# A change to a kernel

A Trainium2 kernel in raw Bass. Each change is traced through the code before it is run; then its result is given, and at the end why.

## The inputs

The reference program's inputs, by name, type and shape:

~~~text
L0_attn_x: float32 [8, 512, 128]
L0_attn_wq: float32 [128, 128]
L0_attn_bq: float32 [128]
L0_attn_wk: float32 [128, 128]
L0_attn_bk: float32 [128]
L0_attn_wv: float32 [128, 128]
L0_attn_bv: float32 [128]
L0_attn_wp: float32 [128, 128]
L0_attn_bp: float32 [128]
L0_ffn_weight: float32 [128, 128]
L0_ffn_bias: float32 [128]
~~~

## The kernel

This version passes the check below. Parts that the changes do not touch are left out, as marked.

~~~python
from contextlib import ExitStack
import numpy as np
import concourse.bass as bass
from concourse import mybir
F32 = mybir.dt.float32
F32R = mybir.dt.float32r
BF16 = mybir.dt.bfloat16
U32 = mybir.dt.uint32
ALU = mybir.AluOpType
ACT = mybir.ActivationFunctionType
X = mybir.AxisListType.X
P = 128
# ... lines 13 to 15 left out
LN_EPS = 1e-5
N_HEAD = 16
MAGIC = 1.5 * 2.0 ** 20
# ... lines 19 to 25 stand in the diff
    NP = H // 2
    NG = H // 4
    SLOTS = 10
    NB = C // BLOCK
    VW = 32
# ... lines 31 to 33 left out
    with ExitStack() as ctx:
        def sb(name, shape, dt=F32):
            return ctx.enter_context(nc.sbuf_tensor(name, shape, dt))
        def ps(name, shape):
            return ctx.enter_context(nc.psum_tensor(name, shape, F32))
        def sem(name):
            return ctx.enter_context(nc.semaphore(name))
        tab = sb("tab", [P, 2 * T + 2 * P])
        cos, sin = tab[:, 0:T], tab[:, T:2 * T]
        ident = tab[:, 2 * T:2 * T + P]
# ... lines 44 to 51 stand in the diff
        half4 = sb("half4", [P, NT])
# ... lines 53 to 60 stand in the diff
        qs = [sb(f"qs{i}", [P, NP, T], F32R) for i in range(2)]
        ks = [sb(f"ks{i}", [P, NP, 2, T], F32R) for i in range(2)]
        val = [sb(f"val{i}", [P, NT, H, VW]) for i in range(2)]
        negmax = sb("negmax", [P, 2, 2, 2, NT])
        maxrow = sb("maxrow", [16, 2, P], F32R)
        prob = [sb(f"prob{i}", [P, SLOTS, T]) for i in range(2)]
# ... lines 67 to 85 left out
        x2 = sb("x2", [P, NT, P])
        max_ps = [ps(f"max_ps{i}", [P, T]) for i in range(3)]
        exp_ps = [ps(f"exp_ps{i}", [P, T]) for i in range(2)]
        val_ps = ps("val_ps", [P, T])
# ... lines 90 to 96 stand in the diff
        parts_out = [sem("q_parts_out"), sem("k_parts_out")]
        q_stacked = sem("q_stacked")
        k_stacked = sem("k_stacked")
        maxrow_in = sem("maxrow_in")
        stored = sem("stored")
        cleared_stacks = sem("cleared_stacks")
        ones_set = sem("ones_set")
        constants_set = sem("constants_set")
        masks_cast = sem("masks_cast")
# ... lines 106 to 111 stand in the diff
        max_full = sem("max_full")
        max_done = sem("max_done")
        exp_full = sem("exp_full")
# ... lines 115 to 142 left out
        nmr2_done = sem("nmr2_done")
        x2_done = sem("x2_done")
        block = ctx.enter_context(nc.Block())
        x_tiles = x.rearrange("b (i p) c -> b p i c", p=P)
        out_tiles = out.rearrange("b (i p) c -> b p i c", p=P)
        EXP_SCALE = float(np.float32(1.0 / np.sqrt(D)))
# ... lines 149 to 172 stand in the diff
            return not is_at(b, B - 2, B - 1)
        def misc_order(b):
            first, last = is_at(b, 0), is_at(b, B - 1)
            order = []
            for (g, k), what in MISC:
                if what in FRONT and not has_front(b) or last and (what == "v" or what == "max" and g == NG - 1):
                    continue
                if what == "linear" and is_at(b, 1):
                    continue
                if first and (what in BACK or what == "y" and g == 0):
                    if what == "y_back":
                        order.append(((g, k), "weights"))
                    continue
                order.append(((g, k), what))
            return order
# ... lines 188 to 196 stand in the diff
            def emptied(self, eng):
                eng.wait_ge(self.free, self.before + 1)
# ... lines 199 to 226 stand in the diff
                sp.dma_start(qs[par][64 * s + 32:64 * s + 33, 2 * g:2 * g + 2, :].bitcast(F32),
                             maxrow[8 * s:8 * s + 8, g % 2, :].bitcast(F32)).then_inc(maxrow_in, 16)
        def load_residual(sp, b):
            if not (is_at(b, 0)):
                sp.wait_ge(mv1_done, b)
# ... lines 232 to 243 stand in the diff
                if isinstance(f, int) and f < 2:
                    sp.wait_ge(cleared_stacks, 3 * (f + 1))
                else:
                    sp.wait_ge(exp_full, NG * SLOTS * (f - 1))
            sp.wait_ge(parts_out[which], PARTS_OUT[which] * (f + 1))
            for s in range(2):
                for r in range(2):
                    rows = slice(64 * s + 16 * r, 64 * s + 16 * r + 16)
                    part = r if which == 0 else 0
                    src = dram[part:part + 2, :, NP * s:NP * s + NP, :].rearrange("r d p t -> (r d) p t")
                    if which == 0:
                        sp.dma_start(qs[par][rows, :, :].bitcast(F32), src).then_inc(q_stacked, 16)
                    else:
                        sp.dma_start(ks[par][rows, :, s, :].bitcast(F32), src).then_inc(k_stacked, 16)
                if which == 0:
                    m = 64 * s + 32
                    sp.dma_start(qs[par][m:m + 1, :, :].bitcast(F32),
                                 ks[par][m + 8:m + 9, :, s, :].bitcast(F32)).then_inc(q_stacked, 16)
        def stack_ones(sp, par):
            sp.wait_ge(ones_set, 1)
# ... lines 264 to 306 stand in the diff
                body(i, 0)
                body(i + 1, 1)
            body(B - 2, 0)
            body(B - 1, 1)
# ... lines 311 to 317 stand in the diff
                use.take(pe)
# ... lines 319 to 331 stand in the diff
                    last = nc.tensor.matmul(use.ps[:, i * P:(i + 1) * P], source[:, i * P:(i + 1) * P],
                                            weights, start=True, stop=True)
                last.then_inc(use.full, 1)
# ... lines 335 to 340 stand in the diff
                if not (isinstance(n, int) and n < ago):
                    pe.wait_ge(max_done, n - ago + 1)
                if u < 4:
                    parts = [(u, 3, 0)]
                    diagonal, mask = bank[:, 3 * P:T], causal_bf[:, 0, :]
# ... lines 346 to 360 left out
            def softmax_bank(b, g, k, par):
                n = NG * SLOTS * b + SLOTS * g + k
                if k == 0:
                    pe.wait_ge(maxrow_in, 32 * (NG * b + g + 1))
# ... lines 365 to 372 left out
                for c, j, at in parts:
                    p, s = head(g, c)
                    last = nc.tensor.matmul(exp_ps[k % 2][:, at:at + T - j * P],
                                            ks[par][:, p, s, j * P:(j + 1) * P],
                                            qs[par][:, p, j * P:T], start=True, stop=True)
                last.then_inc(exp_full, 1)
            def value_part(b, g, j, par):
# ... lines 380 to 383 left out
                for c in range(4):
# ... lines 385 to 392 left out
                    last = nc.tensor.matmul(val_ps[32 * c:32 * c + VW, j * P:T],
                                            val[par][:, j, 4 * g + c, :], pr, start=j == 0, stop=j == 2,
                                            skip_group_check=True)
                if j == 2:
                    last.then_inc(val_full, 1)
            def turn_max(b, g, use):
                pe.wait_ge(max_done, SLOTS * (NG * b + g + 1))
                use.take(pe)
                nc.tensor.transpose(use.ps[0:16, 0:P], negmax[:, g % 2, :, :, :].rearrange("p s q i -> p (s q i)"),
                                    ident).then_inc(use.full, 1)
            def turn_y(b, g, use):
                pe.wait_ge(y_copied, NG * b + g + 1)
# ... lines 405 to 414 left out
            def linear(use, turned):
                turned.emptied(pe)
                token_rows(use, backT, fwT[:, :])
            def turn_weights(use):
                pe.wait_ge(fw_step, 12)
# ... lines 420 to 439 stand in the diff
                first = is_at(b, 0)
                order = dict(misc_order(b))
                for g in range(NG):
                    for k in range(SLOTS):
# ... lines 444 to 448 left out
                        if k in (0, 2, 4, 6) and not (first and g == 0):
# ... lines 450 to 452 left out
                            else:
                                value_part(b, g - 1, j, par)
                        what = order.get((g, k))
                        if what == "max":
                            turn_max(*((b, g + 1) if g < NG - 1 else (b + 1, 0)), misc_use(b, what, g))
# ... lines 458 to 469 stand in the diff
                            turn_y_back(misc_use(b, "y_back"), misc_use(b, "y", 0))
                        if what == "project":
                            project_out(misc_use(b, "project"), misc_use(b, "y_back"))
                        if what == "xd":
# ... lines 474 to 489 left out
            turn_xd(B - 1, TAIL["xd"])
            linear(TAIL["linear"], TAIL["xd"])
        @block.scalar
        def _(act):
# ... lines 494 to 503 stand in the diff
                use.filled(act)
                if not (is_at(b, 0) and g == 0):
                    act.wait_ge(maxrow_in, 32 * n)
                nc.scalar.activation(maxrow[:, g % 2, :], use.ps[0:16, 0:P], ACT.Copy).then_inc(use.free, 1)
            def exponentials(b, g, k):
                n = NG * SLOTS * b + SLOTS * g + k
                act.wait_ge(exp_full, n + 1)
                if k == 0 and not (is_at(b, 0) and g < 2):
                    act.wait_ge(val_full, NG * b + g - 1)
                nc.scalar.activation(prob[g % 2][:, k, :], exp_ps[k % 2][:, :], ACT.Exp,
                                     scale=EXP_SCALE).then_inc(exp_done, 1)
            def copy_y(b, g):
                n = NG * b + g
                act.wait_ge(val_full, n + 1)
                nc.scalar.activation(y_raw[:, g % 2, :], val_ps[:, :], ACT.Copy).then_inc(y_copied, 1)
            def norm(b, which, h, i, ready, done):
                if i == 0:
                    act.wait_ge(ready, b + 1)
                one = nc.scalar.activation(h[:, i, :], h[:, i, :], ACT.Identity,
                                           bias=nmr[:, which, i:i + 1], scale=rstd[:, which, i:i + 1])
                if i == NT - 1:
                    one.then_inc(done, 1)
            act.dma_start(tab[:, 2 * T:], tables[:, 2 * T:]).then_inc(first_in, 16)
# ... lines 527 to 541 stand in the diff
                    for k in range(SLOTS):
                        exponentials(b, g, k)
                        if order.get((g, k)) == "max":
                            if g < NG - 1:
                                max_rows(b, g + 1, misc_use(b, "max", g))
                            else:
                                max_rows(b + 1, 0, misc_use(b, "max", g))
# ... lines 549 to 556 stand in the diff
                                split_hi(b + 2, 1)
                        if is_at(b, 0):
                            if (g, k) == ACT_AT["y_back"]:
                                copy_misc(misc_use(b, "y_back"), fwT[:, :], P)
# ... lines 561 to 582 left out
            copy_misc(TAIL["xd"], backT[:, :])
            for i in range(NT):
                norm(B - 1, 1, x2, i, nmr2_done, x2_done)
        @block.vector
# ... lines 587 to 604 stand in the diff
                V.tensor_tensor(val[par][:, :, :, 0:D],
                                use.ps[:, :].rearrange("p (i h d) -> p i h d", i=NT, d=D), bias,
                                ALU.add).then_inc(use.free, 1)
            def row_maxima(b, g, u):
                dve.wait_ge(max_full, SLOTS * NG * b + SLOTS * g + u + 1)
                bank, _ = max_bank(g, u)
# ... lines 611 to 613 left out
                if u < 4:
                    p, h = u // 2, u % 2
                    reduce(nm[:, h, p, 3:4], bank[:, :]).then_inc(max_done, 1)
                elif u < 8:
                    p, h = (u - 4) // 2, u % 2
                    reduce(nm[:, h, p, 2:3], bank[:, 0:3 * P])
                    reduce(nm[:, h, p, 0:1], bank[:, 3 * P:T]).then_inc(max_done, 1)
# ... lines 621 to 623 left out
            def norm_y(b, g, use):
                use.filled(dve)
                src = use.ps[:, :].rearrange("p (i c w) -> p i c w", i=NT, w=VW)
                V.reciprocal(rden[:, :, :], src[:, :, :, D]).then_inc(rden_set, 1)
                dve.wait_ge(rden_set, NG * b + g + 1)
                r = rden[:, :, :].rearrange("p i (c a) -> p i c a", a=1).broadcast_to([P, NT, 4, D])
                V.tensor_tensor(y_tok[:, :, 4 * g:4 * g + 4, :], src[:, :, :, 0:D], r, ALU.mult)\
                    .then_inc(use.free, 1)
# ... lines 632 to 639 stand in the diff
                use.emptied(dve)
                for i in range(NT):
                    last = V.bn_stats(stats[:, which, i, :], h[:, i, :])
                last.then_inc(st_done, 1)
            def moments(b, which, st_done, mv_done):
                ready = b + 1
                if not isinstance(b, int):
                    dve.reg_mov(ready_reg, ready)
                    ready = dve.snap(ready_reg)
                dve.wait_ge(first_in, 16)
                dve.wait_ge(st_done, ready)
                for i in range(NT):
                    last = V.bn_aggr(mv[:, which, i, :], stats[:, which, i, :])
                last.then_inc(mv_done, 1)
            def shift(b, which, rstd_done, done):
                dve.wait_ge(rstd_done, b + 1)
                V.scalar_tensor_tensor(nmr[:, which, :], mv[:, which, :, 0], -1.0, rstd[:, which, :],
                                       ALU.mult, ALU.mult).then_inc(done, 1)
            def block_scales(b):
# ... lines 659 to 665 left out
                V.reciprocal(mxi[:, :], mxs[:, :]).then_inc(mxi_done, 1)
            def binades(b):
# ... lines 668 to 670 left out
            def magic(b):
# ... lines 672 to 675 left out
            def lower(b):
# ... lines 677 to 679 left out
            def quantize_weights():
# ... lines 681 to 695 left out
                step(9, V.scalar_tensor_tensor(o, m, MAGIC_ODD, a, ALU.mult, ALU.add))
                step(10, V.scalar_tensor_tensor(o, m, -MAGIC_ODD, o, ALU.mult, ALU.add))
                step(11, V.tensor_tensor(o, o, r, ALU.min))
                step(12, V.tensor_tensor(o, o, spread(scl), ALU.mult))
# ... lines 700 to 711 stand in the diff
            for u in range(SLOTS):
                row_maxima(0, 1, u)
            def body(b, par):
                first, last = is_at(b, 0), is_at(b, B - 1)
                order = dict(misc_order(b))
                for g in range(NG):
                    for k in range(SLOTS):
                        if g < 2:
                            row_maxima(b, g + 2, k)
                        elif not last:
                            row_maxima(b + 1, g - 2, k)
# ... lines 723 to 731 stand in the diff
                            add_residual(b - 1, misc_use(b, "project"), x1, x_res, xb_done)
                        if what == "linear":
                            add_residual(b - 2, misc_use(b, "linear"), x2, x1_bias, x1b_done)
# ... lines 735 to 777 left out
            row_stats(B - 1, TAIL["linear"], 1, x2, st2_done)
            moments(B - 1, 1, st2_done, mv2_done)
            shift(B - 1, 1, rstd2_done, nmr2_done)
        @block.gpsimd
# ... lines 782 to 796 stand in the diff
                if not isinstance(n, int):
                    gp.reg_mov(ready_reg, ready)
                    ready = gp.snap(ready_reg)
                gp.wait_ge(masks_cast, 3)
                gp.wait_ge(exp_done, ready)
                pr = prob[g % 2]
                if m < 2:
                    at, pattern = pr[:, 2 * m:2 * m + 2, 0:P], [[0, 2], [1, P]]
                elif m < 4:
                    at, pattern = pr[:, 2 * m:2 * m + 2, 0:2 * P], [[0, 2], [0, 2], [1, P]]
                else:
                    at = pr[:, 8:10, :].rearrange("p j (w c) -> p (j w) c", c=2 * P)[:, :, 0:P]
# ... lines 809 to 811 left out
            def bias_residual(b):
                gp.wait_ge(res_loaded, 16 * (b + 1))
                if not (is_at(b, 0)):
                    gp.wait_ge(mv1_done, b)
                bias = brow[:, 1, :].rearrange("p (a c) -> p a c", a=1).broadcast_to([P, NT, P])
                G.tensor_tensor(x_res[:, :, :], x_res[:, :, :], bias, ALU.add).then_inc(xb_done, 1)
            def deviation(b, which, ready, mid, done):
                gp.wait_ge(ready, b + 1)
                G.tensor_tensor(vpe[:, which, :], mv[:, which, :, 1], eps4[:, :], ALU.add).then_inc(mid, 1)
                gp.wait_ge(mid, b + 1)
                G.tensor_tensor(rstd[:, which, :], vpe[:, which, :], half4[:, :], ALU.pow).then_inc(done, 1)
            def over_scales(b):
                gp.wait_ge(mxi_done, b + 1)
                inv = mxi[:, :].rearrange("p (n a) -> p n a", a=1).broadcast_to([P, NT * NB, BLOCK])
                G.tensor_tensor(xq[:, :, :], x1[:, :, :].rearrange("p i (n c) -> p (i n) c", c=BLOCK), inv,
                                ALU.mult).then_inc(xq_done, 1)
            def bias_x1(b):
                gp.wait_ge(x1_done, b + 1)
                if not (is_at(b, 0)):
                    gp.wait_ge(mv2_done, b)
                bias = brow[:, 2, :].rearrange("p (a c) -> p a c", a=1).broadcast_to([P, NT, P])
                G.tensor_tensor(x1_bias[:, :, :], x1[:, :, :], bias, ALU.add).then_inc(x1b_done, 1)
            def round_add(b, odd):
                gp.wait_ge(mag_done, b + 1)
                G.tensor_tensor(rnd[:, odd, :, :], xq[:, :, :], mag[:, odd, :, :], ALU.add).then_inc(add_done, 1)
            def round_sub(b, odd):
                gp.wait_ge(add_done, 2 * b + 1 + odd)
                G.tensor_tensor(rnd[:, odd, :, :], rnd[:, odd, :, :], mag[:, odd, :, :], ALU.subtract)\
                    .then_inc(rnd_done if odd else even_done, 1)
            def dequantize(b):
                gp.wait_ge(min_done, b + 1)
                s = mxs[:, :].rearrange("p (n a) -> p n a", a=1).broadcast_to([P, NT * NB, BLOCK])
                G.tensor_tensor(rnd[:, 1, :, :], rnd[:, 0, :, :], s, ALU.mult).then_inc(xd_done, 1)
            G.memset(qs[0][:, :, :].bitcast(F32), 0.0).then_inc(cleared_stacks, 1)
# ... lines 846 to 852 stand in the diff
            gp.wait_ge(first_in, 16 * N_FIRST)
# ... lines 854 to 867 stand in the diff
            def body(b, par):
                for g in range(NG):
                    for k in range(SLOTS):
                        if k % 2 == 1:
# ... lines 872 to 884 stand in the diff
                            if (g, k) == POOL_AT["deviation1"]:
                                deviation(b - 1, 0, mv1_done, vpe1_done, rstd1_done)
                            if (g, k) == POOL_AT["over_scales"]:
                                over_scales(b - 1)
# ... lines 889 to 920 left out
def constants(T, C):
    D = C // N_HEAD
    half = D // 2
    i = np.arange(half, dtype=np.float32)
# ... lines 925 to 933 stand in the diff
def kernel(L0_attn_x, L0_attn_wq, L0_attn_bq, L0_attn_wk, L0_attn_bk, L0_attn_wv, L0_attn_bv, L0_attn_wp,
           L0_attn_bp, L0_ffn_weight, L0_ffn_bias):
    import concourse.bacc as bacc
    from concourse.bass_utils import run_bass_kernel_spmd
# ... lines 938 to 954 stand in the diff
           for n, a in arrays.items()]
    out = nc.dram_tensor("y", (B, T, C), F32, kind="ExternalOutput").ap()
    build_layer(nc, *aps, out)
    r = run_bass_kernel_spmd(nc, [arrays], core_ids=[0])
    return r.results[0]["y"]
~~~

## The check

Each version is built for the chip and then run in the instruction-level simulator with its race detector on. The run must end, and the outputs must be finite and agree with the reference within bounds. A version can fail by a data race, a semaphore race, a deadlock, NaN or inf, wrong values, a read of memory that it has not written, or a refusal by the build. The simulator fills memory that was never written with NaN and refuses most reads of bytes that still belong to an earlier tile. The race detector takes semaphore waits and drains, with what follows from them, as order. Queue order serves between TensorE's matmuls and transposes, except in the row-tile case below; on another engine it does not order a compute instruction's write after an earlier compute instruction's read, whatever the distance. It also counts as data races, when nothing orders them, two engines on one PSUM bank and 32-partition quadrant, reads included; two matmuls from different row tiles of one tiling mode into one bank and quadrant; and two Pool instructions in which different Q7 cores both read or both write the same 16 partitions, the cores being counted from each operand's start partition. A wait on an engine's compute instruction covers its earlier compute instructions. Most reads of SBUF or PSUM bytes last written under another tensor's name are refused, padding included.

## Change 1, to the kernel above

~~~diff
--- before.py
+++ after.py
@@ -19,7 +19,7 @@
 MAGIC_ODD = MAGIC + 0.125
 EXPONENT_BITS = 0x7F800000
 NEG = -3.0e38
-def build_layer(nc, x, proj_wT, ffn_w, bias_cols, bias_rows, tables, out):
+def build_layer(nc, x, xT_in, proj_wT, ffn_w, bias_cols, bias_rows, tables, out):
     B, T, C = x.shape
     H, D = N_HEAD, C // N_HEAD
     NT = T // P
@@ -44,8 +44,8 @@
         causal = tab[:, 2 * T + P:2 * T + 2 * P]
         ident_bf = sb("ident_bf", [P, P], BF16)
         causal_bf = sb("causal_bf", [P, 2, P], BF16)
-        wT = sb("wT", [P, 6, P])
-        WQ, WQS, WK, WKS, WV, WO = range(6)
+        wT = sb("wT", [P, 4, P])
+        WQ, WK, WV, WO = range(4)
         bcol = sb("bcol", [P, 4])
         brow = sb("brow", [P, 3, P])
         eps4 = sb("eps4", [P, NT])
@@ -53,8 +53,7 @@
         fw = sb("fw", [P, NB, BLOCK])
         fw_s = sb("fw_s", [P, 4, NB])
         fwT = sb("fwT", [P, P])
-        x_in = sb("x_in", [P, NT, P])
-        xT = sb("xT", [P, T])
+        xT = [sb(f"xT{i}", [P, T]) for i in range(2)]
         rot_a = sb("rot_a", [P, 2, T])
         rot_b = sb("rot_b", [P, 2, T])
         part_hi = sb("part_hi", [P, 2, T], F32R)
@@ -90,7 +89,7 @@
         misc_ps = [ps(f"misc{i}", [P, T]) for i in range(2)]
         first_in = sem("first_in")
         const_in = sem("const_in")
-        ones_in = sem("ones_in")
+        ones_in = [sem(f"ones_in{i}") for i in range(2)]
         fw_in = sem("fw_in")
         x_loaded = sem("x_loaded")
         res_loaded = sem("res_loaded")
@@ -106,6 +105,8 @@
         fw_step = sem("fw_step")
         misc_full = [sem(f"misc_full{i}") for i in range(2)]
         misc_free = [sem(f"misc_free{i}") for i in range(2)]
+        swapped = sem("swapped")
+        sine_done = sem("sine_done")
         rotated = sem("rotated")
         hi_done = sem("hi_done")
         lo_done = sem("lo_done")
@@ -149,24 +150,24 @@
         N_FIRST, N_CONST = 3, 3
         PARTS_OUT = (16 * 3, 16 * 2)
         Q_STACKED, K_STACKED = 16 * 6, 16 * 4
-        MISC = [((0, 1), "linear"), ((0, 3), "max"), ((0, 7), "v"), ((0, 9), "y"),
-                ((1, 1), "y_back"), ((1, 3), "max"), ((1, 5), "project"), ((1, 7), "xT"), ((1, 9), "y"),
-                ((2, 1), "q"), ((2, 3), "max"), ((2, 5), "q_swap"), ((2, 7), "k"), ((2, 9), "y"),
-                ((3, 1), "k_swap"), ((3, 3), "max"), ((3, 8), "xd"), ((3, 9), "y")]
-        ACT_AT = {"y_back": (1, 1), "xT": (1, 8), "q_hi": (2, 9), "k_hi": (3, 5), "xd": (3, 8),
-                  "norm1": [(2, 0), (2, 1), (2, 2), (2, 3)], "norm2": [(0, 8), (0, 9), (1, 0), (1, 2)]}
-        DVE_AT = {"stats2": (0, 3), "moments2": (0, 4), "shift2": (0, 8),
-                  "stats1": (1, 6), "moments1": (1, 7), "shift1": (2, 0), "block_scales": (2, 4),
-                  "binades": (2, 6), "magic": (2, 8), "lower": (3, 4)}
-        POOL_AT = {"deviation2": (0, 6), "bias1": (1, 2), "deviation1": (1, 8), "over_scales": (2, 4),
-                   "q_sum": (2, 6), "add_even": (2, 8), "add_odd": (2, 9), "sub_even": (3, 0),
-                   "sub_odd": (3, 2), "q_lo": (3, 3), "k_sum": (3, 4), "dequantize": (3, 5),
-                   "k_lo": (3, 6), "bias2": (3, 8)}
-        FRONT = ["xT", "q", "q_swap", "k", "k_swap"]
+        MISC = [((0, 1), "linear"), ((0, 3), "max"), ((0, 5), "q"), ((0, 7), "v"), ((0, 9), "y"),
+                ((1, 1), "y_back"), ((1, 3), "max"), ((1, 5), "project"), ((1, 7), "k"), ((1, 9), "y"),
+                ((2, 3), "max"), ((2, 9), "y"),
+                ((3, 3), "max"), ((3, 8), "xd"), ((3, 9), "y")]
+        ACT_AT = {"q_swap": (0, 5), "k_swap": (1, 7), "y_back": (1, 1), "q_hi": (1, 4), "k_hi": (2, 5),
+                  "xd": (3, 8), "norm1": [(2, 0), (2, 1), (2, 2), (2, 3)],
+                  "norm2": [(0, 8), (0, 9), (1, 0), (1, 2)]}
+        DVE_AT = {"stats2": (0, 3), "moments2": (0, 4), "q_cos": (0, 6), "q_sin": (0, 7),
+                  "shift2": (0, 8), "stats1": (1, 6), "moments1": (1, 7), "k_cos": (1, 8),
+                  "k_sin": (2, 1), "shift1": (2, 0), "block_scales": (2, 4), "binades": (2, 6),
+                  "magic": (2, 8), "lower": (3, 3)}
+        POOL_AT = {"deviation2": (0, 6), "q_sum": (1, 0), "bias1": (1, 2), "q_lo": (1, 6),
+                   "deviation1": (1, 8), "k_sum": (2, 2), "over_scales": (2, 4), "k_lo": (2, 6),
+                   "add_even": (2, 8), "add_odd": (2, 9), "sub_even": (3, 0), "sub_odd": (3, 2),
+                   "dequantize": (3, 4), "bias2": (3, 6)}
+        FRONT = ["q", "k"]
         BACK = ["y_back", "project", "xd", "linear"]
-        N_BEFORE = 2 * len(FRONT) + 2
         FIRST_LOOPED, END_LOOPED = 2, B - 3
-        assert len(MISC) % 2 == 0
         def is_at(b, *ns):
             return isinstance(b, int) and b in ns
         def has_front(b):
@@ -188,9 +189,9 @@
         def place(what, g=None):
             return [at for at, w in MISC if w == what and g in (None, at[0])][0]
         class Use:
-            def __init__(self, at, batches=0):
+            def __init__(self, at, before):
                 self.bank, self.ps = at % 2, misc_ps[at % 2]
-                self.before = at // 2 + batches * (len(MISC) // 2)
+                self.before = at // 2 + before[at % 2]
                 self.full, self.free = misc_full[self.bank], misc_free[self.bank]
             def filled(self, eng):
                 eng.wait_ge(self.full, self.before + 1)
@@ -199,28 +200,28 @@
             def take(self, eng):
                 if not (isinstance(self.before, int) and self.before == 0):
                     eng.wait_ge(self.free, self.before)
+        BEFORE = {what: Use(i, (0, 0)) for i, what in enumerate(["q0", "k0", "v", "q1", "k1", "max"])}
+        def uses_before(b):
+            counts = [len(BEFORE)] + [len(misc_order(a)) for a in range(b)]
+            return [sum((n + 1 - bank) // 2 for n in counts) for bank in range(2)]
         def misc_use(b, what, g=None):
-            at = [w if p == place(what, g) else None for p, w in misc_order(b)]
-            at = [i for i, w in enumerate(at) if w is not None][0]
+            at = [place_at for place_at, _ in misc_order(b)].index(place(what, g))
             if isinstance(b, int):
-                return Use(N_BEFORE + sum(len(misc_order(a)) for a in range(b)) + at)
-            looped = N_BEFORE + sum(len(misc_order(a)) for a in range(FIRST_LOOPED))
-            return Use(looped + at, b - FIRST_LOOPED)
-        N_ALL = N_BEFORE + sum(len(misc_order(b)) for b in range(B))
-        TAIL = {what: Use(N_ALL + i)
+                return Use(at, uses_before(b))
+            looped = uses_before(FIRST_LOOPED)
+            return Use(at, [looped[bank] + (b - FIRST_LOOPED) * ((len(MISC) + 1 - bank) // 2) for bank in range(2)])
+        TAIL = {what: Use(i, uses_before(B))
                 for i, what in enumerate(["linear_before", "y", "y_back", "project", "xd", "linear"])}
-        BEFORE = [{what: Use(6 * f + i) for i, what in enumerate(FRONT)} for f in range(2)]
-        BEFORE_V, BEFORE_MAX = Use(5), Use(N_BEFORE - 1)
         def max_bank(g, u):
             m = SLOTS * (g % 2) + u
             before = [j for j in range(m - 2 * SLOTS, m) if (j % (2 * SLOTS)) % 3 == m % 3][-1]
             return max_ps[m % 3], m - before
         def head(g, c):
             return 2 * g + c // 2, c % 2
-        def load_x(sp, f, use=None):
-            if use is not None:
-                use.filled(sp)
-            sp.dma_start(x_in[:, :, :], x_tiles[f]).then_inc(x_loaded, 16)
+        def load_x(sp, f, par, use):
+            use.filled(sp)
+            sp.wait_ge(ones_set, 1)
+            sp.dma_start(xT[par][:, :], xT_in[f]).then_inc(x_loaded, 16)
         def send_max_rows(sp, b, g, use, par):
             use.emptied(sp)
             for s in range(2):
@@ -232,12 +233,12 @@
             sp.dma_start(x_res[:, :, :], x_tiles[b]).then_inc(res_loaded, 16)
         def write_parts(sp, f, which):
             dram = (q_dram, k_dram)[which]
-            if is_at(f, 1):
-                sp.wait_ge((q_stacked, k_stacked)[which], (Q_STACKED, K_STACKED)[which])
+            if not is_at(f, 0):
+                sp.wait_ge((q_stacked, k_stacked)[which], (Q_STACKED, K_STACKED)[which] * f)
             sp.wait_ge(lo_done, 2 * f + 1 + which)
             for part, src in enumerate((part_hi[:, which, :].bitcast(F32), rot_b[:, which, :],
                                         part_hi[:, which, :].bitcast(F32))[:3 - which]):
-                sp.dma_start(dram[part].rearrange("d h t -> h d t"), src).then_inc(parts_out[which], 16)
+                sp.dma_start(dram[part].rearrange("d h t -> (d h) t"), src).then_inc(parts_out[which], 16)
         def stack(sp, f, par, which):
             dram = (q_dram, k_dram)[which]
             if which == 0:
@@ -264,43 +265,43 @@
             sp.wait_ge(cleared_stacks, 3 * (par + 1))
             for s in range(2):
                 m = 64 * s + 32
-                sp.dma_start(ks[par][m:m + 1, :, s, :].bitcast(F32), prob[0][0:NP, 0, :]).then_inc(ones_in, 16)
+                sp.dma_start(ks[par][m:m + 1, :, s, :].bitcast(F32), prob[0][0:NP, 0, :]).then_inc(ones_in[par], 16)
         def store(sp, b):
             sp.wait_ge(x2_done, b + 1)
             sp.dma_start(out_tiles[b], x2[:, :, :]).then_inc(stored, 16)
         @block.sync
         def _(sp):
-            load_x(sp, 0)
+            sp.dma_start(xT[0][:, :], xT_in[0]).then_inc(first_in, 16)
             sp.dma_start(wT[:, :, :], proj_wT).then_inc(first_in, 16)
             sp.dma_start(tab[:, 0:2 * T], tables[:, 0:2 * T]).then_inc(const_in, 16)
-            load_x(sp, 1, BEFORE[0]["xT"])
+            sp.dma_start(xT[1][:, :], xT_in[1]).then_inc(x_loaded, 16)
             write_parts(sp, 0, 0)
             stack(sp, 0, 0, 0)
+            stack_ones(sp, 0)
             write_parts(sp, 1, 0)
-            stack_ones(sp, 0)
             write_parts(sp, 1, 1)
             stack_ones(sp, 1)
-            send_max_rows(sp, 0, 0, BEFORE_MAX, 0)
+            send_max_rows(sp, 0, 0, BEFORE["max"], 0)
             def body(b, par):
+                if has_front(b):
+                    load_x(sp, b + 2, par, BEFORE["v"] if is_at(b, 0) else misc_use(b - 1, "v"))
                 if not is_at(b, B - 1):
                     stack(sp, b + 1, 1 - par, 0)
                 send_max_rows(sp, b, 1, misc_use(b, "max", 0), par)
                 if not is_at(b, 0):
                     load_residual(sp, b - 1)
-                if has_front(b):
-                    load_x(sp, b + 2, misc_use(b - 1, "xT") if not is_at(b, 0) else BEFORE[1]["xT"])
                 if not is_at(b, B - 1):
                     stack(sp, b + 1, 1 - par, 1)
                 send_max_rows(sp, b, 2, misc_use(b, "max", 1), par)
+                if has_front(b):
+                    write_parts(sp, b + 2, 0)
                 if not is_at(b, 0, 1):
                     store(sp, b - 2)
                 send_max_rows(sp, b, 3, misc_use(b, "max", 2), par)
                 if has_front(b):
-                    write_parts(sp, b + 2, 0)
+                    write_parts(sp, b + 2, 1)
                 if not is_at(b, B - 1):
                     send_max_rows(sp, b + 1, 0, misc_use(b, "max", 3), 1 - par)
-                if has_front(b):
-                    write_parts(sp, b + 2, 1)
             body(0, 0)
             body(1, 1)
             with sp.Fori(FIRST_LOOPED, END_LOOPED, 2) as i:
@@ -311,7 +312,15 @@
             load_residual(sp, B - 1)
             store(sp, B - 2)
             store(sp, B - 1)
-            sp.wait_ge(stored, 16 * B)
+            sp.wait_ge(stored, 16 * B + 1)
+        def rotate_sum(eng, f, which):
+            eng.wait_ge(sine_done, 2 * f + 1 + which)
+            eng.tensor_tensor(rot_a[:, which, :], rot_a[:, which, :], rot_b[:, which, :], ALU.add)\
+                .then_inc(rotated, 1)
+        def split_lo(eng, f, which):
+            eng.wait_ge(hi_done, 2 * f + 1 + which)
+            eng.tensor_tensor(rot_b[:, which, :], rot_a[:, which, :], part_hi[:, which, :].bitcast(F32),
+                              ALU.subtract).then_inc(lo_done, 1)
         @block.tensor
         def _(pe):
             def transposes(use, src):
@@ -319,13 +328,12 @@
                 for i in range(NT):
                     last = nc.tensor.transpose(use.ps[:, i * P:(i + 1) * P], src(i), ident)
                 last.then_inc(use.full, 1)
-            def turn_x(f, use):
-                pe.wait_ge(x_loaded, 16 * (f + 1))
-                transposes(use, lambda i: x_in[:, i, :])
-            def project_front(use, w, turned):
-                turned.emptied(pe)
+            def project_front(f, use, w, par):
+                if not is_at(f, 0):
+                    pe.wait_ge(x_loaded, 16 * f)
                 use.take(pe)
-                nc.tensor.matmul(use.ps[:, :], wT[:, w, :], xT[:, :], start=True, stop=True).then_inc(use.full, 1)
+                nc.tensor.matmul(use.ps[:, :], wT[:, w, :], xT[par][:, :], start=True, stop=True)\
+                    .then_inc(use.full, 1)
             def token_rows(use, source, weights):
                 use.take(pe)
                 for i in range(NT):
@@ -335,6 +343,8 @@
             def score_unit(b, g, u, par):
                 n = SLOTS * NG * b + SLOTS * g + u
                 bank, ago = max_bank(g, u)
+                if u == 0 and g == 0 and is_at(b, 1):
+                    pe.wait_ge(ones_in[1], 16 * 2)
                 if u == 0:
                     pe.wait_ge(q_stacked, Q_STACKED * (b + 1))
                     pe.wait_ge(k_stacked, K_STACKED * (b + 1))
@@ -420,20 +430,17 @@
                 use.take(pe)
                 nc.tensor.transpose(use.ps[:, 0:P], fw_t[:, 3, :, :].rearrange("p n c -> p (n c)"),
                                     ident).then_inc(use.full, 1)
-            def fronts(f, uses):
-                for what, w in (("q", WQ), ("q_swap", WQS), ("k", WK), ("k_swap", WKS)):
-                    project_front(uses[what], w, uses["xT"])
             pe.wait_ge(first_in, 16 * N_FIRST)
-            turn_x(0, BEFORE[0]["xT"])
-            fronts(0, BEFORE[0])
-            token_rows(BEFORE_V, xT, wT[:, WV, :])
-            turn_x(1, BEFORE[1]["xT"])
-            fronts(1, BEFORE[1])
+            project_front(0, BEFORE["q0"], WQ, 0)
+            project_front(0, BEFORE["k0"], WK, 0)
+            token_rows(BEFORE["v"], xT[0], wT[:, WV, :])
+            project_front(1, BEFORE["q1"], WQ, 1)
+            project_front(1, BEFORE["k1"], WK, 1)
             pe.wait_ge(masks_cast, 3)
-            pe.wait_ge(ones_in, 16 * 4)
+            pe.wait_ge(ones_in[0], 16 * 2)
             for u in range(SLOTS):
                 score_unit(0, 0, u, 0)
-            turn_max(0, 0, BEFORE_MAX)
+            turn_max(0, 0, BEFORE["max"])
             for u in range(SLOTS):
                 score_unit(0, 1, u, 0)
             def body(b, par):
@@ -458,12 +465,9 @@
                         if what == "y":
                             turn_y(*((b, g - 1) if g > 0 else (b - 1, NG - 1)), misc_use(b, what, g))
                         if what == "v":
-                            token_rows(misc_use(b, "v"), xT, wT[:, WV, :])
-                        if what == "xT":
-                            turn_x(b + 2, misc_use(b, "xT"))
-                        if what in ("q", "q_swap", "k", "k_swap"):
-                            w = {"q": WQ, "q_swap": WQS, "k": WK, "k_swap": WKS}[what]
-                            project_front(misc_use(b, what), w, misc_use(b, "xT"))
+                            token_rows(misc_use(b, "v"), xT[1 - par], wT[:, WV, :])
+                        if what in ("q", "k"):
+                            project_front(b + 2, misc_use(b, what), WQ if what == "q" else WK, par)
                         if what == "weights":
                             turn_weights(misc_use(b, "y_back"))
                         if what == "y_back":
@@ -494,10 +498,15 @@
             def copy_misc(use, dst, width=T):
                 use.filled(act)
                 nc.scalar.activation(dst, use.ps[:, 0:width], ACT.Copy).then_inc(use.free, 1)
+            def swap(f, use, which):
+                use.filled(act)
+                if not is_at(f, 0):
+                    act.wait_ge(parts_out[which], PARTS_OUT[which] * f)
+                for to, at in ((0, 64), (64, 0)):
+                    last = nc.scalar.activation(rot_b[to:to + 64, which, :], use.ps[at:at + 64, :], ACT.Copy)
+                last.then_inc(swapped, 1)
             def split_hi(f, which):
                 act.wait_ge(rotated, 2 * f + 1 + which)
-                if not (is_at(f, 0)):
-                    act.wait_ge(parts_out[which], PARTS_OUT[which] * f)
                 nc.scalar.activation(part_hi[:, which, :], rot_a[:, which, :], ACT.Copy).then_inc(hi_done, 1)
             def max_rows(b, g, use):
                 n = NG * b + g
@@ -527,15 +536,17 @@
             act.dma_start(bcol[:, :], bias_cols).then_inc(first_in, 16)
             act.dma_start(brow[:, :, :], bias_rows).then_inc(const_in, 16)
             act.dma_start(fw[:, :, :], ffn_w.rearrange("o (n c) -> o n c", c=BLOCK)).then_inc(const_in, 16)
-            copy_misc(BEFORE[0]["xT"], xT[:, :])
+            swap(0, BEFORE["q0"], 0)
+            swap(0, BEFORE["k0"], 1)
             split_hi(0, 0)
             split_hi(0, 1)
             write_parts(act, 0, 1)
             stack(act, 0, 0, 1)
-            copy_misc(BEFORE[1]["xT"], xT[:, :])
+            swap(1, BEFORE["q1"], 0)
+            swap(1, BEFORE["k1"], 1)
             split_hi(1, 0)
             split_hi(1, 1)
-            max_rows(0, 0, BEFORE_MAX)
+            max_rows(0, 0, BEFORE["max"])
             def body(b, par):
                 order = dict(misc_order(b))
                 for g in range(NG):
@@ -549,8 +560,10 @@
                         if k == 7 and not (is_at(b, 0) and g == 0):
                             copy_y(*((b, g - 1) if g > 0 else (b - 1, NG - 1)))
                         if has_front(b):
-                            if (g, k) == ACT_AT["xT"]:
-                                copy_misc(misc_use(b, "xT"), xT[:, :])
+                            if (g, k) == ACT_AT["q_swap"]:
+                                swap(b + 2, misc_use(b, "q"), 0)
+                            if (g, k) == ACT_AT["k_swap"]:
+                                swap(b + 2, misc_use(b, "k"), 1)
                             if (g, k) == ACT_AT["q_hi"]:
                                 split_hi(b + 2, 0)
                             if (g, k) == ACT_AT["k_hi"]:
@@ -587,18 +600,20 @@
         def _(dve):
             V = nc.vector
             ready_reg = dve.alloc_register("stats_ready")
-            def rotate_part(f, use, which, sine):
-                use.filled(dve)
-                if not (is_at(f, 0)):
-                    dve.wait_ge(parts_out[which], PARTS_OUT[which] * f)
-                dst = (rot_b if sine else rot_a)[:, which, :]
-                w = 2 * which + sine
-                V.scalar_tensor_tensor(dst, use.ps[:, :], bcol[:, w:w + 1], sin if sine else cos,
+            def rotate_cos(f, use, which):
+                dve.wait_ge(swapped, 2 * f + 1 + which)
+                w = 2 * which
+                V.scalar_tensor_tensor(rot_a[:, which, :], use.ps[:, :], bcol[:, w:w + 1], cos,
                                        ALU.add, ALU.mult).then_inc(use.free, 1)
+            def rotate_sin(f, which):
+                dve.wait_ge(swapped, 2 * f + 1 + which)
+                w = 2 * which + 1
+                V.scalar_tensor_tensor(rot_b[:, which, :], rot_b[:, which, :], bcol[:, w:w + 1], sin,
+                                       ALU.add, ALU.mult).then_inc(sine_done, 1)
             def set_values(f, use, par):
                 use.filled(dve)
                 if isinstance(f, int) and f < 2:
-                    dve.wait_ge(constants_set, 3)
+                    dve.wait_ge(constants_set, 2)
                 else:
                     dve.wait_ge(val_full, NG * (f - 1))
                 bias = brow[:, 0, :].rearrange("p (a h d) -> p a h d", a=1, d=D).broadcast_to([P, NT, H, D])
@@ -632,8 +647,8 @@
             def add_residual(b, use, h, other, other_ready):
                 use.filled(dve)
                 dve.wait_ge(other_ready, b + 1)
-                if h is x2 and not is_at(b, 0):
-                    dve.wait_ge(stored, 16 * b)
+                if h is x2:
+                    dve.wait_ge(stored, 16 * b + 1)
                 V.tensor_tensor(h[:, :, :], use.ps[:, :].rearrange("p (i c) -> p i c", i=NT), other[:, :, :],
                                 ALU.add).then_inc(use.free, 1)
             def row_stats(b, use, which, h, st_done):
@@ -700,12 +715,16 @@
             V.memset(ks[0][:, :, 0, :].bitcast(F32), 0.0).then_inc(cleared_stacks, 1)
             dve.wait_ge(first_in, 16 * N_FIRST)
             dve.wait_ge(const_in, 16 * N_CONST)
-            def rotations(f, uses):
-                for w, what in enumerate(("q", "q_swap", "k", "k_swap")):
-                    rotate_part(f, uses[what], w // 2, w % 2)
-            rotations(0, BEFORE[0])
-            set_values(0, BEFORE_V, 0)
-            rotations(1, BEFORE[1])
+            for which, use in enumerate((BEFORE["q0"], BEFORE["k0"])):
+                rotate_cos(0, use, which)
+                rotate_sin(0, which)
+                rotate_sum(dve, 0, which)
+            split_lo(dve, 0, 0)
+            split_lo(dve, 0, 1)
+            set_values(0, BEFORE["v"], 0)
+            for which, use in enumerate((BEFORE["q1"], BEFORE["k1"])):
+                rotate_cos(1, use, which)
+                rotate_sin(1, which)
             quantize_weights()
             for u in range(SLOTS):
                 row_maxima(0, 0, u)
@@ -723,9 +742,12 @@
                         what = order.get((g, k))
                         if what == "y":
                             norm_y(*((b, g - 1) if g > 0 else (b - 1, NG - 1)), misc_use(b, "y", g))
-                        if what in ("q", "q_swap", "k", "k_swap"):
-                            w = ("q", "q_swap", "k", "k_swap").index(what)
-                            rotate_part(b + 2, misc_use(b, what), w // 2, w % 2)
+                        if has_front(b):
+                            for which, name in enumerate("qk"):
+                                if (g, k) == DVE_AT[name + "_cos"]:
+                                    rotate_cos(b + 2, misc_use(b, name), which)
+                                if (g, k) == DVE_AT[name + "_sin"]:
+                                    rotate_sin(b + 2, which)
                         if what == "v":
                             set_values(b + 1, misc_use(b, "v"), 1 - par)
                         if what == "project":
@@ -782,15 +804,6 @@
         def _(gp):
             G = nc.gpsimd
             ready_reg = gp.alloc_register("mask_ready")
-            def rotate_sum(f, which, plain, swapped):
-                plain.emptied(gp)
-                swapped.emptied(gp)
-                G.tensor_tensor(rot_a[:, which, :], rot_a[:, which, :], rot_b[:, which, :], ALU.add)\
-                    .then_inc(rotated, 1)
-            def split_lo(f, which):
-                gp.wait_ge(hi_done, 2 * f + 1 + which)
-                G.tensor_tensor(rot_b[:, which, :], rot_a[:, which, :], part_hi[:, which, :].bitcast(F32),
-                                ALU.subtract).then_inc(lo_done, 1)
             def mask(b, g, m):
                 n = NG * SLOTS * b + SLOTS * g
                 ready = n + 2 * m + 2
@@ -846,7 +859,7 @@
             G.memset(ks[0][:, :, 1, :].bitcast(F32), 0.0).then_inc(cleared_stacks, 1)
             G.memset(prob[0][0:NP, 0, :], 1.0).then_inc(ones_set, 1)
             G.memset(eps4[:, :], LN_EPS).then_inc(constants_set, 1)
-            G.memset(half4[:, :], -0.5).then_inc(constants_set, 1)
+            G.memset(half4[:, :], -0.5).then_inc(stored, 1)
             for v in val:
                 last = G.memset(v[:, :, :, D:VW], 1.0)
             last.then_inc(constants_set, 1)
@@ -854,14 +867,10 @@
             G.tensor_copy(ident_bf[:, :], ident).then_inc(masks_cast, 1)
             for w in range(2):
                 G.tensor_copy(causal_bf[:, w, :], causal).then_inc(masks_cast, 1)
-            rotate_sum(0, 0, BEFORE[0]["q"], BEFORE[0]["q_swap"])
-            split_lo(0, 0)
-            rotate_sum(0, 1, BEFORE[0]["k"], BEFORE[0]["k_swap"])
-            split_lo(0, 1)
-            rotate_sum(1, 0, BEFORE[1]["q"], BEFORE[1]["q_swap"])
-            rotate_sum(1, 1, BEFORE[1]["k"], BEFORE[1]["k_swap"])
-            split_lo(1, 0)
-            split_lo(1, 1)
+            rotate_sum(gp, 1, 0)
+            rotate_sum(gp, 1, 1)
+            split_lo(gp, 1, 0)
+            split_lo(gp, 1, 1)
             for h in range(2):
                 G.memset(ks[1][:, :, h, :].bitcast(F32), 0.0).then_inc(cleared_stacks, 1)
             G.memset(qs[1][:, :, :].bitcast(F32), 0.0).then_inc(cleared_stacks, 1)
@@ -872,13 +881,13 @@
                             mask(b, g, k // 2)
                         if has_front(b):
                             if (g, k) == POOL_AT["q_sum"]:
-                                rotate_sum(b + 2, 0, misc_use(b, "q"), misc_use(b, "q_swap"))
+                                rotate_sum(gp, b + 2, 0)
                             if (g, k) == POOL_AT["k_sum"]:
-                                rotate_sum(b + 2, 1, misc_use(b, "k"), misc_use(b, "k_swap"))
+                                rotate_sum(gp, b + 2, 1)
                             if (g, k) == POOL_AT["q_lo"]:
-                                split_lo(b + 2, 0)
+                                split_lo(gp, b + 2, 0)
                             if (g, k) == POOL_AT["k_lo"]:
-                                split_lo(b + 2, 1)
+                                split_lo(gp, b + 2, 1)
                         if not is_at(b, 0):
                             if (g, k) == POOL_AT["bias1"]:
                                 bias_residual(b - 1)
@@ -925,9 +934,10 @@
     theta = (np.float32(1.0) / np.power(np.float32(10000.0), np.float32(2.0) * i / np.float32(D))).astype(np.float32)
     angle = np.arange(T, dtype=np.float32)[:, None] * theta[None, :]
     c, s = np.cos(angle).astype(np.float32), np.sin(angle).astype(np.float32)
-    d = np.arange(C) % D
-    cos = c[:, d // 2].T
-    sin = s[:, d // 2].T * np.where(d % 2 == 0, -1.0, 1.0).astype(np.float32)[:, None]
+    p = np.arange(C)
+    d2, odd = p % (C // 2) // N_HEAD, p // (C // 2)
+    cos = c[:, d2].T
+    sin = s[:, d2].T * np.where(odd == 0, -1.0, 1.0).astype(np.float32)[:, None]
     ident = np.eye(C, dtype=np.float32)
     causal = np.where(np.arange(C)[None, :] > np.arange(C)[:, None], np.float32(NEG), np.float32(0.0))
     return np.ascontiguousarray(np.concatenate([cos, sin, ident, causal], axis=1).astype(np.float32))
@@ -938,17 +948,18 @@
     x = np.ascontiguousarray(L0_attn_x)
     B, T, C = x.shape
     D = C // N_HEAD
-    o = np.arange(C)
-    order = ((o % 64) // D * 2 + o // 64) * D + o % D
+    p = np.arange(C)
+    head = 2 * (p % (N_HEAD // 2)) + p % N_HEAD // (N_HEAD // 2)
+    order = head * D + 2 * (p % (C // 2) // N_HEAD) + p // (C // 2)
     swapped = order ^ 1
     wq, wk, wv, wp = (np.asarray(w) for w in (L0_attn_wq, L0_attn_wk, L0_attn_wv, L0_attn_wp))
     bq, bk = np.asarray(L0_attn_bq), np.asarray(L0_attn_bk)
     proj = np.ascontiguousarray(np.stack(
-        [wq[order].T, wq[swapped].T, wk[order].T, wk[swapped].T, wv.T, wp.T], axis=1))
+        [wq[order].T, wk[order].T, wv.T, wp.T], axis=1))
     cols = np.ascontiguousarray(np.stack([bq[order], bq[swapped], bk[order], bk[swapped]], axis=1))
     rows = np.ascontiguousarray(np.broadcast_to(
         np.stack([np.asarray(L0_attn_bv), np.asarray(L0_attn_bp), np.asarray(L0_ffn_bias)])[None], (P, 3, C)))
-    arrays = {"x": x, "proj_wT": proj, "ffn_w": np.ascontiguousarray(L0_ffn_weight), "bias_cols": cols,
+    arrays = {"x": x, "xT": np.ascontiguousarray(x.transpose(0, 2, 1)), "proj_wT": proj, "ffn_w": np.ascontiguousarray(L0_ffn_weight), "bias_cols": cols,
               "bias_rows": rows, "tables": constants(T, C)}
     nc = bacc.Bacc("TRN2", target_bir_lowering=False, num_devices=1)
     aps = [nc.dram_tensor(n, a.shape, mybir.dt.from_np(a.dtype), kind="ExternalInput").ap()
~~~

### Trace

1. The diff, hunk by hunk.
- Signature: `xT_in` is added. `wT` shrinks to 4 slots. `x_in` goes, and `xT` becomes two `[P, T]` buffers.
- Semaphores: `ones_in` becomes a pair; `swapped` and `sine_done` are new.
- Tables: MISC loses the `xT` and swap projections, and ACT_AT, DVE_AT and POOL_AT change with it. `Use` takes per-bank counts.
- Sync: `load_x` writes `xT[par]`. The first load goes to `first_in`. `write_parts` waits for every f > 0. The DRAM rearrange is flattened. `stored` gets +1 in its waits.
- TensorE: `project_front` waits `x_loaded`. `ones_in[0]` is waited before scoring, `ones_in[1]` at batch 1.
- ScalarE: `swap` copies PSUM halves into `rot_b`.
- VectorE: `rotate_cos`, `rotate_sin`, and at f = 0 the sum and the low part. `set_values` waits `constants_set` 2.
- Pool: the `half4` memset increments `stored` by 1; only f = 1 is rotated in the prologue.
- Host: new channel order, tables, and the `xT` array.

2. `first_in`: who increments it now? Sync issues `sp.dma_start(xT[0][:, :], xT_in[0]).then_inc(first_in, 16)` and `sp.dma_start(wT[:, :, :], proj_wT).then_inc(first_in, 16)`. ScalarE issues `act.dma_start(tab[:, 2 * T:], ...).then_inc(first_in, 16)` and `act.dma_start(bcol[:, :], bias_cols).then_inc(first_in, 16)`. That is four DMAs, 64 in all. Before the change there were three (`wT`, the tail of `tab`, `bcol`), since the old `load_x(sp, 0)` went to `x_loaded`.

3. Who waits? `pe.wait_ge(first_in, 16 * N_FIRST)`, and the same on VectorE and Pool. The constant is context in the diff: `N_FIRST, N_CONST = 3, 3`. So the waits ask for 48 out of 64. The removed `pe.wait_ge(x_loaded, 16 * (f + 1))` used to guard x at f = 0; the new code has `if not is_at(f, 0): pe.wait_ge(x_loaded, 16 * f)`, which skips f = 0. Nothing else on TensorE guards `xT[0]`.

4. Can 48 be met without a needed operand? The four DMAs come from two issuing queues with no waits between them. The Trainium skill's DMA page says completion is not FIFO per issuing engine, and that with a shared semaphore early engine completions of one DMA can fill the count of another. So 48 can come from `xT[0]`, `tab` and `bcol` with `wT` in flight, from `wT`, `tab` and `bcol` with `xT[0]` in flight, or from a mix of partial counts. The next PE instruction is `project_front(0, BEFORE["q0"], WQ, 0)`, which reads both `wT` and `xT[0]`. This does not close: the wait can be met by different increments, and the data under it is unordered.

5. `const_in`: the `tab` front, `brow` and `fw` give 3 × 16 = 48, and N_CONST is 3. Closed.

6. `x_loaded`: `xT[1]` gives 16 and f = 1 waits 16. Could the load for f = 2 fill that count? Sync reaches `load_x(sp, 2, ...)` only after `write_parts(sp, 1, 0)`, which waits `lo_done` 3. That follows the q1 projection, which follows the PE wait on 16. Closed. The overwrite of `xT[0]` waits for `BEFORE["v"]` to be filled, after q0 and k0. Closed.

7. `stored`: Pool adds 1 and each store adds 16. VectorE at b = 0 now waits 1. Could a store's increments meet it? `store(0)` waits `x2_done` 1, which follows that VectorE wait, so only the Pool memset can meet it. Later waits of 16b + 1 need the memset and all b stores, and store b follows them. The final wait is 16B + 1, the full total. The skill advises a dedicated semaphore that is 0 at first DMA use; this one holds 1, so the exact counts remain reachable but the advice is not kept.

8. `constants_set`: `eps4` and the last `val` memset give 2, and VectorE waits 2. The wait on the last `val` memset covers the earlier `half4` memset. Closed.

9. Prologue rotations. Banks: q0 0, k0 1, v 0, q1 1, k1 0, max 1. q1 waits free[1] ≥ 1 (the k0 cosine). k1 waits free[0] ≥ 2 (the q0 cosine and v). `swap` reads PSUM before `rotate_cos`, which waits `swapped`, so ScalarE and VectorE do not meet on the bank. `rotate_sum(dve, 0, w)` waits `sine_done` w + 1. Pool's `rotate_sum(gp, 1, 0)` waits 3, which comes after both VectorE sums and both VectorE `split_lo`, so the shared counts of `rotated` and `lo_done` stay ordered. `swap(1, ..., 0)` waits `parts_out[0]` 48 before it writes `rot_b`. Closed.

10. `stack_ones(sp, 1)` reads `prob[0][0:NP, 0, :]` and increments `ones_in[1]`. Is that read over before `exponentials(0, 0, 0)` writes `prob[0][:, 0, :]`? The removed `pe.wait_ge(ones_in, 16 * 4)` covered both stacks before any score. Now only `ones_in[0]` is waited, and `ones_in[1]` only under `is_at(b, 1)`. The exponential waits `exp_full`, which waits `maxrow_in` 32. Those DMAs are issued on Sync after `stack_ones(sp, 1)`, but issue order is not completion order. The ones copy has a slowest dim of 8 on both sides. Whether the `maxrow` copy covers all its engines is not traced here. If not, this would be a second, later fault: a write after an unfinished DMA read.

11. `write_parts` for f ≥ 2 waits stack totals of f batches. `stack(sp, b + 1, ..)` is issued earlier in the same body, so no cycle appears. Operands of `swap` start at partitions 0 and 64 on ScalarE, one input each; nothing there is illegal by the skill.

12. Weighing. Step 4 is met first: the very first wait of three engines asks for three of four unordered DMAs. It is a semaphore count that different increments can satisfy, on every schedule. The same hole shows as a data race on `xT[0]` or `wT`, and step 10 may add a data race later. The forecast is a semaphore race at `first_in`, with a data race as the nearest alternative.

Verdict before the run: it fails with a semaphore race (chance of passing: 4 in 100).

### Result

The version failed with a semaphore race.

~~~text
SemaphoreRace: PE (I-398) waits for semaphore $100 first_in >= 48, which can be met by SP (I-52) (incremented it to 16), Activation (I-3323) (incremented it to 32), SP (I-53) (incremented it to 48) and also by Activation (I-3323) (incremented it to 32), SP (I-53) (incremented it to 48), Activation (I-3324) (incremented it to 64): on hardware the wait may pass after either.
~~~

## Trying a fix

Steps 2 to 4 found it: SP I-52 and I-53 and Activation I-3323 and I-3324 put 64 on `first_in`, while PE I-398 waits for 48. `N_FIRST` must be 4. Pool's clear of `ks[0]`, no longer behind `lo_done`, also needs a wait on ScalarE, and one is added for step 10's read.

~~~diff
--- before.py
+++ after.py
@@ -148,5 +148,5 @@
         out_tiles = out.rearrange("b (i p) c -> b p i c", p=P)
         EXP_SCALE = float(np.float32(1.0 / np.sqrt(D)))
-        N_FIRST, N_CONST = 3, 3
+        N_FIRST, N_CONST = 4, 3
         PARTS_OUT = (16 * 3, 16 * 2)
         Q_STACKED, K_STACKED = 16 * 6, 16 * 4
@@ -542,4 +542,5 @@
             split_hi(0, 1)
             write_parts(act, 0, 1)
+            act.wait_ge(cleared_stacks, 3)
             stack(act, 0, 0, 1)
             swap(1, BEFORE["q1"], 0)
@@ -548,4 +549,5 @@
             split_hi(1, 1)
             max_rows(0, 0, BEFORE["max"])
+            act.wait_ge(ones_in[1], 16 * 2)
             def body(b, par):
                 order = dict(misc_order(b))
~~~

A wait for 64 counts all four DMAs. `cleared_stacks` reaches 3 before Pool waits on anything, and its later increments follow `sine_done` 3, so ScalarE neither deadlocks nor races there. `ones_in[1]` reaches 32 after the rotations ScalarE has already served, before any exponential overwrites `prob[0]`. The main risk is a fault in left-out lines or in the moved steady-state slots, or the mixed counts on `stored`. Chance of passing: 77 in 100.

The patched version passed the check.

The pass confirms that the full total closes the `first_in` race; the patched version was not run on a chip. The patch cures it and keeps the moved load. The two ScalarE waits were tested only together with `N_FIRST`, so neither is proven needed. By the printed lines, the first orders Pool's clear of `ks[0]` before the stack; the second orders the read of `prob[0][0:NP, 0, :]` by `stack_ones(sp, 1)` before the first exponential writes it. The third count of `cleared_stacks` is VectorE's memset of `ks[0]`, not Pool's, so Pool's place in its code does not show that 3 is reached before Pool waits; the count is still reached, because both engines issue those memsets ahead of their own waits on `first_in`.

## Why change 1 failed

The deciding rule is that different increments must not meet one wait; it comes from the message and the check. In the kernel before, three DMAs matched the count of 48, and x had its own `pe.wait_ge(x_loaded, 16 * (f + 1))`. The Trainium skill's DMA page gives the chip side: completion is not FIFO per issuing engine, and DMAs sharing a semaphore fill each other's counts. A chip could read stale operands; not run.

The trace in hindsight. The forecast was right, by the reported cause. Steps 2 to 4 decided it, and they hold. Step 10 leaves a second fault open; lines 365 to 372 of `softmax_bank` are left out. No run reported it, and the patched version waits for `ones_in[1]` before the first exponential, so its pass does not tell whether the check would have raised it. The trace does not mention that `stack(act, 0, 0, 1)` lost its order after Pool's clear of `ks[0]` when the first `split_lo` moved to VectorE; the patched version waits there too, and no run with `N_FIRST` at 4 lacked that wait. The result settles the `first_in` doubt; the pass raised nothing against steps 5 to 9 and 11 with those waits in place.

To carry over. When a change moves a DMA onto an existing semaphore, recount every increment against the constant in each wait, because on unordered DMAs a wait below their full total can pass with any one of them still in flight. An increment that is ordered after the wait, or after the increments that the wait counts, may be left out of that total.
